# A change to a kernel

A Trainium2 kernel in raw Bass. Each change is traced through the code before it is run; then its result is given, and at the end why.

## The inputs

From the reference program:

~~~python
kernel_name = 'mk_recurrent_d2_jaxref_r8_5c15aa'
~~~

The reference program's inputs, by name, type and shape:

~~~text
L0_attn_hidden_states: float32 [8, 256, 256]
L0_attn_qkv_w: float32 [6144, 256]
L0_attn_out_w: float32 [256, 2048]
L0_attn_gate_w: float32 [2048, 256]
L0_attn_norm_w: float32 [2048]
L0_ffn_weight: int8 [256, 256]
L0_ffn_w_scale: float32 [256, 1]
L0_ffn_bias: float32 [256]
L1_attn_Wq: float32 [256, 256]
L1_attn_bq: float32 [256]
L1_attn_Wk: float32 [256, 256]
L1_attn_bk: float32 [256]
L1_attn_Wv: float32 [256, 256]
L1_attn_bv: float32 [256]
L1_attn_Wo: float32 [256, 256]
L1_attn_bo: float32 [256]
L1_ffn_expert_bias: float32 [8]
L1_ffn_gate_w: float32 [8, 256]
L1_ffn_w1: float32 [8, 128, 256]
L1_ffn_w2: float32 [8, 256, 128]
L1_ffn_w3: float32 [8, 128, 256]
L1_ffn_sw1: float32 [128, 256]
L1_ffn_sw2: float32 [256, 128]
L1_ffn_sw3: float32 [128, 256]
~~~

## The kernel

This version passes the check below. Parts that the changes do not touch are left out, as marked.

~~~python
from contextlib import ExitStack
import concourse.bass as bass
from concourse import mybir
ALU = mybir.AluOpType
ACT = mybir.ActivationFunctionType
AX = mybir.AxisListType
F32 = mybir.dt.float32
F32R = mybir.dt.float32r
F16 = mybir.dt.float16
BF16 = mybir.dt.bfloat16
I8 = mybir.dt.int8
I32 = mybir.dt.int32
U32 = mybir.dt.uint32
P = 128
BATCHES, SEQ, HID = 8, 256, 256
TOK = BATCHES * SEQ
TILES = TOK // P
CH = HID // P
HEADS0, D0 = 32, 64
PAIRS = HEADS0 // 2
GROUP = 512
GROUPS = TOK // GROUP
GT = GROUP // P
COLS = 4 * P
WROW = CH * COLS + HID + 1
STEPS = PAIRS * GROUPS
BODY = 2 * GROUPS
ROUND = 12582912.0
HEADS1, D1 = 16, 16
EXPERTS = 8
EX = EXPERTS + 1
EG = 3
BT = SEQ // P
UNITS = BT * (EX // EG)
QKVR = 3 * HID + EXPERTS
def wait(eng, sem, value):
    if isinstance(value, int) and value <= 0:
        return
    eng.wait_ge(sem, value)
def slopes():
    base = 1.0 / 2.0 ** (8.0 / HEADS0)
    factor = 1.0 - 0 / (32 - 1 + 1e-05) + 1e-05
    return [base ** (h + 1.0) * factor for h in range(HEADS0)]
def build(nc, x_d, w0_d, ffn_w_d, ffn_sc_d, ffn_b_d, wqkv1_d, wo1_d, bq_d, bk_d, bv_d, bo_d,
          ebias_d, w13_d, w2_d, out_d):
    with ExitStack() as keep:
        def ksb(name, shape, dt):
            return keep.enter_context(nc.sbuf_tensor(name, shape, dt))
        bank = [keep.enter_context(nc.psum_tensor(f"bank{i}", [P, 512], F32)) for i in range(8)]
# ... lines 50 to 56 left out
        wqkv_in = keep.enter_context(nc.semaphore("wqkv_in"))
        with ExitStack() as layer0:
            def sb(name, shape, dt):
                return layer0.enter_context(nc.sbuf_tensor(name, shape, dt))
# ... lines 61 to 69 left out
            w0_in = [layer0.enter_context(nc.semaphore(f"w0_in{i}")) for i in range(2)]
# ... lines 71 to 76 left out
def normalise(nc, bank, x, ident, identb, xn_hi, xn_lo, decay, ssq, acc, mv, rstd, wb, w_sc, bias,
              stage, w0_in, wqkv, wqkv_in, x_d, w0_d, ffn_w_d, ffn_sc_d, ffn_b_d, wqkv1_d):
    with ExitStack() as ctx:
        def sb(name, shape, dt):
            return ctx.enter_context(nc.sbuf_tensor(name, shape, dt))
        def sem(name):
            return ctx.enter_context(nc.semaphore(name))
# ... lines 84 to 107 left out
        NG = TILES // 4
        NB = TILES // 2
        EXPS = HEADS0 // NB
        @block.sync
        def _(sp):
            xv = x_d.rearrange("(g t p) d -> g p t d", g=NG, p=P)
            for g in range(NG):
                sp.dma_start(x[:, 4 * g:4 * g + 4, :], xv[g]).then_inc(x_in[g], 16)
            for i in range(2):
                sp.dma_start(stage[i][:], w0_d[i]).then_inc(w0_in[i], 16)
            sp.dma_start(w8[:], ffn_w_d.rearrange("(c p) n -> p c n", p=P)).then_inc(w_in, 16)
            sp.dma_start(w_sc[:], ffn_sc_d).then_inc(w_in, 16)
            sp.dma_start(bias[:], ffn_b_d).then_inc(w_in, 16)
            sp.dma_start(wqkv[:], wqkv1_d.rearrange("(c p) n -> p c n", p=P)).then_inc(wqkv_in, 16)
        @block.gpsimd
        def _(pool):
# ... lines 124 to 140 left out
            for q in range(4):
                pool.wait_ge(decay_exp, (q + 1) * HEADS0 // 4)
                heads = slice(q * HEADS0 // 4, (q + 1) * HEADS0 // 4)
                pool.affine_select(out=decay[:, heads, 0:P], in_=decay[:, heads, 0:P], compare_op=ALU.is_ge,
                                   fill=0.0, base=0, pattern=[[0, HEADS0 // 4], [1, P]], channel_multiplier=-1)\
                    .then_inc(decay_ready, 1)
        @block.vector
        def _(dve):
            def moments(g):
                dve.wait_ge(x_in[g], 16)
                for t in range(4 * g, 4 * g + 4):
                    dve.bn_stats(stats[:, t, :], x[:, t, :]).then_inc(stats_done, 1)
                for t in range(4 * g, 4 * g + 4):
                    dve.wait_ge(stats_done, t + 1)
                    dve.bn_aggr(mv[:, t, :], stats[:, t, :]).then_inc(mv_done, 1)
                dve.wait_ge(mv_done, 4 * g + 4)
                s = slice(4 * g, 4 * g + 4)
                dve.tensor_scalar(var[:, s], mv[:, s, 1], 1e-5, None, ALU.add).then_inc(var_done, 1)
            def centre(g):
                dve.wait_ge(rstd_done, g + 1)
                if g >= 2:
                    dve.wait_ge(xT_done, 2 * g - 2)
                for t in range(4 * g, 4 * g + 4):
                    dve.tensor_scalar(xn[:, t % 8, :], x[:, t, :], mv[:, t, 0:1], rstd[:, t:t + 1],
                                      ALU.subtract, ALU.mult).then_inc(xn_done, 1)
            def low(g):
                for b in range(2 * g, 2 * g + 2):
                    dve.wait_ge(hi_done, b + 1)
                    c = slice(b * SEQ, (b + 1) * SEQ)
                    dve.tensor_tensor(xn_lo[:, :, c], bank[b % 4][:].rearrange("p (c n) -> p c n", c=CH),
                                      xn_hi[:, :, c].bitcast(F32), ALU.subtract).then_inc(lo_done, 1)
            moments(0)
            for g in range(NG):
# ... lines 174 to 182 left out
        def _(act):
            act.wait_ge(dist_ready, 2)
            for b in range(NB):
                for h in range(EXPS * b, EXPS * b + EXPS):
                    act.activation(decay[:, h, :], dist[:], ACT.Exp, scale=-float(slopes()[h]))\
                        .then_inc(decay_exp, 1)
                act.wait_ge(xT_done, b + 1)
                act.activation(xn_hi[:, :, b * SEQ:(b + 1) * SEQ],
                               bank[b % 4][:].rearrange("p (c n) -> p c n", c=CH), ACT.Copy).then_inc(hi_done, 1)
        @block.tensor
        def _(pe):
            pe.wait_ge(idents, 2)
            for b in range(NB):
                pe.wait_ge(xn_done, 2 * b + 2)
                if b >= 4:
                    pe.wait_ge(lo_done, b - 3)
                for m in range(2):
                    for c in range(CH):
                        last = pe.transpose(bank[b % 4][:, c * SEQ + m * P:c * SEQ + (m + 1) * P],
                                            xn[:, (2 * b + m) % 8, c * P:(c + 1) * P], ident[:])
                last.then_inc(xT_done, 1)
def linear_attention(nc, bank, ident, identb, xn_hi, xn_lo, decay, acc, ssq, x, g16, mv, rstd,
                     wb, w_sc, bias, stage, w_in, w0_d):
    with ExitStack() as ctx:
        def sb(name, shape, dt):
            return ctx.enter_context(nc.sbuf_tensor(name, shape, dt))
        def sem(name):
            return ctx.enter_context(nc.semaphore(name))
        w_hi = [sb(f"w_hi{i}", [P, CH, COLS], F32R) for i in range(2)]
        w_lo = [sb(f"w_lo{i}", [P, CH, COLS], F32R) for i in range(2)]
        wo = [sb(f"wo{i}", [P, HID], F32) for i in range(2)]
        wo_hi = [sb(f"wo_hi{i}", [P, HID], F32R) for i in range(2)]
        wo_lo = [sb(f"wo_lo{i}", [P, HID], F32R) for i in range(2)]
        q = sb("q", [P, 2, GROUP], F32)
        k = sb("k", [P, 2, GROUP], F32)
        vT = sb("vT", [P, GROUP], F32)
        v = sb("v", [P, GT, P], F32)
        th = sb("th", [P, 2, GROUP], F32)
        aw = sb("aw", [P, 4, 3 * P], F32)
        gated = sb("gated", [P, GROUP], F32)
        gated_hi = sb("gated_hi", [P, 2, GROUP], F32R)
        gated_lo = sb("gated_lo", [P, 2, GROUP], F32R)
        sq = sb("sq", [P, 2, GROUP], F32)
        mean_now = sb("mean_now", [P, BT], F32)
        rstd_now = sb("rstd_now", [P, BT], F32)
        xq = sb("xq", [P, BT, HID], F32)
        absmax = sb("absmax", [P, BT], F32)
        in_sc = sb("in_sc", [P, BT], F32)
        in_inv = sb("in_inv", [P, BT], F32)
        q16 = sb("q16", [P, BT, HID], BF16)
        qT = sb("qT", [P, CH, SEQ], BF16)
        z = sb("z", [P, BT, HID], F32)
        z16 = sb("z16", [P, BT, HID], F16)
        thz = sb("thz", [P, BT, HID], F32)
        sg16 = sb("sg16", [P, BT, HID], F16)
        w_split = sem("w_split")
        w_hi_done = sem("w_hi_done")
        wo_ready = sem("wo_ready")
        projected = sem("projected")
        activated = sem("activated")
        scored = sem("scored")
        decayed = sem("decayed")
        attended = sem("attended")
        squared = sem("squared")
        ssq_added = sem("ssq_added")
        gated_done = sem("gated_done")
        gated_high = sem("gated_high")
        gated_split = sem("gated_split")
        wo_high = sem("wo_high")
        wo_split = sem("wo_split")
        v_turned = sem("v_turned")
        v_copied = sem("v_copied")
        out_done = sem("out_done")
        int8_step = sem("int8_step")
        q_turned = sem("q_turned")
        linear_done = sem("linear_done")
        z_tanh = sem("z_tanh")
        acc_done = sem("acc_done")
        block = ctx.enter_context(nc.Block())
        LINKS = 13
        def sequence(tensor, b):
            return tensor[:, 2 * b:2 * b + 2] if isinstance(b, int) else tensor[:, bass.ds(2 * b, 2)]
        @block.sync
        def _(sp):
            def load(pair, i):
                wait(sp, w_split, pair - 1)
                wait(sp, wo_ready, pair - 1)
                sp.dma_start(stage[i][:], w0_d[pair]).then_inc(w_in[i], 16)
            with sp.Fori(1, PAIRS // 2) as it:
                load(2 * it, 0)
                load(2 * it + 1, 1)
        @block.gpsimd
        def _(pool):
            def split(pair, i):
                pool.wait_ge(w_hi_done, pair + 1)
                wide = stage[i][:, 0:CH * COLS].rearrange("p (c n) -> p c n", c=CH)
                pool.tensor_tensor(w_lo[i][:], wide, w_hi[i][:].bitcast(F32), ALU.subtract).then_inc(w_split, 1)
            def split_out_weights(pair, i):
                pool.wait_ge(wo_high, pair + 1)
                pool.tensor_tensor(wo_lo[i][:], wo[i][:], wo_hi[i][:].bitcast(F32), ALU.subtract)\
                    .then_inc(wo_split, 1)
            def split_gated(t, s):
                pool.wait_ge(gated_high, t + 1)
                pool.tensor_tensor(gated_lo[:, s % 2, :], gated[:], gated_hi[:, s % 2, :].bitcast(F32),
                                   ALU.subtract).then_inc(gated_split, 1)
            def add_squares(t, s):
                pool.wait_ge(squared, t + 1)
                g = s % GROUPS
                wait(pool, ssq_added, t + 1 - GROUPS)
                pool.tensor_tensor(ssq[:, g * GROUP:(g + 1) * GROUP], ssq[:, g * GROUP:(g + 1) * GROUP],
                                   sq[:, s % 2, :], ALU.add).then_inc(ssq_added, 1)
            def steps(it, last=False):
                for s in range(BODY):
                    add_squares(it * BODY + s, s)
                    split_gated(it * BODY + s, s)
                    if s == 0:
                        split(2 * it + 1, 1)
                    if s == 1:
                        split_out_weights(2 * it + 1, 1)
                    if s == GROUPS and not last:
                        split(2 * it + 2, 0)
                    if s == GROUPS + 1 and not last:
                        split_out_weights(2 * it + 2, 0)
            split(0, 0)
            split_out_weights(0, 0)
            steps(0)
            with pool.Fori(1, STEPS // BODY - 1) as it:
                steps(it)
            steps(STEPS // BODY - 1, True)
        @block.scalar
        def _(act):
            def silu(n, s, what, src, dst):
                act.wait_ge(projected, 4 * n + what + 1)
                act.activation(dst, src, ACT.Silu).then_inc(activated, 1)
            def qkv(n, s):
                silu(n, s, 0, bank[0][:], q[:, s % 2, :])
                silu(n, s, 1, bank[1][:], k[:, s % 2, :])
                silu(n, s, 2, bank[0][:], vT[:])
            def gate(n, s):
                act.wait_ge(projected, 4 * n + 4)
                wait(act, gated_done, n - 1)
                act.activation(th[:, s % 2, :], bank[1][:], ACT.Tanh, scale=0.5).then_inc(activated, 1)
            def high_weights(pair, i, turn):
                wait(act, projected, 4 * GROUPS * (pair - 1))
                act.wait_ge(w_in[i], 16 * (turn + 1))
                act.activation(w_hi[i][:], stage[i][:, 0:CH * COLS].rearrange("p (c n) -> p c n", c=CH),
                               ACT.Copy).then_inc(w_hi_done, 1)
            def high_out_weights(pair, i):
                act.wait_ge(wo_ready, pair + 1)
                wait(act, out_done, 2 * GROUPS * (pair - 1))
                act.activation(wo_hi[i][:], wo[i][:], ACT.Copy).then_inc(wo_high, 1)
            def high_gated(t, s):
                act.wait_ge(gated_done, t + 1)
                wait(act, out_done, 2 * t - 2)
                act.activation(gated_hi[:, s % 2, :], gated[:], ACT.Copy).then_inc(gated_high, 1)
            def square(t, s):
                act.wait_ge(attended, t + 1)
                wait(act, ssq_added, t - 1)
                act.activation(sq[:, s % 2, :], bank[4][:], ACT.Square).then_inc(squared, 1)
            def tanh_z(b):
                act.wait_ge(int8_step, LINKS * b + 12)
                act.activation(thz[:], z16[:], ACT.Tanh, scale=0.5).then_inc(z_tanh, 1)
            def steps(it, last=False):
                for s in range(BODY):
                    t = it * BODY + s
                    more = not (last and s == BODY - 1)
                    if s == 7:
                        tanh_z(it)
                    if s == 0:
                        high_weights(2 * it + 1, 1, it)
                    if s == GROUPS and not last:
                        high_weights(2 * it + 2, 0, it + 1)
                    if more:
                        qkv(t + 1, s + 1)
                    square(t, s)
                    if more:
                        gate(t + 1, s + 1)
                    high_gated(t, s)
                    if s == 0:
                        high_out_weights(2 * it + 1, 1)
                    if s == GROUPS and not last:
                        high_out_weights(2 * it + 2, 0)
            high_weights(0, 0, 0)
# ... lines 366 to 368 left out
            steps(0)
            with act.Fori(1, STEPS // BODY - 1) as it:
                steps(it)
            steps(STEPS // BODY - 1, True)
        @block.vector
        def _(dve):
            def out_weights(pair, i, turn):
                wait(dve, wo_split, pair - 1)
                dve.wait_ge(w_in[i], 16 * (turn + 1))
                dve.tensor_scalar(wo[i][:], stage[i][:, CH * COLS:CH * COLS + HID],
                                  stage[i][:, WROW - 1:WROW], 0.5, ALU.mult, ALU.mult).then_inc(wo_ready, 1)
            def decays(t, j, pair):
                dve.wait_ge(scored, 4 * t + j + 1)
                head = 2 * pair + j % 2
                dve.tensor_tensor(aw[:, j, 0:2 * P], bank[2 + j % 2][:, 0:2 * P], decay[:, head, :], ALU.mult)
                dve.tensor_tensor(aw[:, j, 2 * P:3 * P], bank[2 + j % 2][:, 2 * P:3 * P],
                                  decay[:, head, 0:P], ALU.mult).then_inc(decayed, 1)
            def copy_v(n):
                dve.wait_ge(v_turned, n + 1)
                dve.tensor_copy(v[:].rearrange("p t n -> p (t n)"), bank[7][:]).then_inc(v_copied, 1)
            def gates(t, s):
                dve.wait_ge(squared, t + 1)
                dve.wait_ge(activated, 4 * t + 4)
                wait(dve, gated_split, t)
                dve.scalar_tensor_tensor(gated[:], th[:, s % 2, :], 1.0, bank[4][:], ALU.add, ALU.mult)\
                    .then_inc(gated_done, 1)
            def accumulate(t, s, u):
                dve.wait_ge(out_done, 2 * t + u + 1)
                wait(dve, acc_done, 2 * (t - GROUPS) + u + 1)
                m = GT * (s % GROUPS) + 2 * u
                part = acc[:, m:m + 2, :].rearrange("p t n -> p (t n)")
                dve.tensor_tensor(part, bank[5 + u][:], part, ALU.add).then_inc(acc_done, 1)
            def int8_layer(b, s):
                k = LINKS * b
                def link(n):
                    dve.wait_ge(int8_step, k + n)
                if s == 0:
                    dve.tensor_copy(mean_now[:], sequence(mv, b)[:, :, 0]).then_inc(int8_step, 1)
                    dve.tensor_copy(rstd_now[:], sequence(rstd, b)).then_inc(int8_step, 1)
                if s == 1:
                    link(2)
                    for m in range(BT):
                        last = dve.tensor_scalar(xq[:, m, :], sequence(x, b)[:, m, :], mean_now[:, m:m + 1],
                                                 rstd_now[:, m:m + 1], ALU.subtract, ALU.mult)
                    last.then_inc(int8_step, 1)
                if s == 2:
                    link(3)
                    dve.tensor_reduce(absmax[:], xq[:], AX.X, ALU.max, apply_absolute_value=True)\
                        .then_inc(int8_step, 1)
                    link(4)
                    dve.tensor_scalar(in_sc[:], absmax[:], 1e-7, 1.0 / 127.0, ALU.max, ALU.mult)\
                        .then_inc(int8_step, 1)
                    link(5)
                    dve.reciprocal(in_inv[:], in_sc[:]).then_inc(int8_step, 1)
                if s == 3:
                    link(6)
                    for m in range(BT):
                        last = dve.tensor_scalar(xq[:, m, :], xq[:, m, :], in_inv[:, m:m + 1], ROUND,
                                                 ALU.mult, ALU.add)
                    last.then_inc(int8_step, 1)
                    link(7)
                    dve.tensor_scalar(xq[:], xq[:], ROUND + 127.0, ROUND - 128.0, ALU.min, ALU.max)\
                        .then_inc(int8_step, 1)
                if s == 4:
                    link(8)
                    dve.tensor_scalar(q16[:], xq[:], -ROUND, None, ALU.add).then_inc(int8_step, 1)
                if s == 5:
                    dve.wait_ge(q_turned, b + 1)
                    dve.tensor_copy(qT[:], bank[7][:, 0:HID].bitcast(BF16).rearrange("p (c n) -> p c n", c=CH))\
                        .then_inc(int8_step, 1)
                if s == 6:
                    dve.wait_ge(linear_done, b + 1)
                    for m in range(BT):
                        last = dve.scalar_tensor_tensor(z[:, m, :], bank[7][:, m * HID:(m + 1) * HID],
                                                        in_sc[:, m:m + 1], w_sc[:], ALU.mult, ALU.mult)
                    last.then_inc(int8_step, 1)
                    link(11)
                    for m in range(BT):
                        last = dve.tensor_tensor(z16[:, m, :], z[:, m, :], bias[:], ALU.add)
                    last.then_inc(int8_step, 1)
                if s == 7:
                    dve.wait_ge(z_tanh, b + 1)
                    dve.tensor_scalar(sg16[:], thz[:], 0.5, 0.5, ALU.mult, ALU.add).then_inc(int8_step, 1)
                    link(13)
                    dve.tensor_tensor(sequence(g16, b), z16[:], sg16[:], ALU.mult)
            def steps(it, last=False):
                for s in range(BODY):
                    t = it * BODY + s
                    for j in range(4):
                        decays(t, j, 2 * it + s // GROUPS)
                    for u in range(2):
                        if s or not isinstance(it, int) or it:
                            accumulate(t - 1, s + BODY - 1, u)
                    int8_layer(it, s)
                    gates(t, s)
                    if not (last and s == BODY - 1):
                        copy_v(t + 1)
                    if s == 0:
                        out_weights(2 * it + 1, 1, it)
                    if s == GROUPS and not last:
                        out_weights(2 * it + 2, 0, it + 1)
            out_weights(0, 0, 0)
            copy_v(0)
            steps(0)
            with dve.Fori(1, STEPS // BODY - 1) as it:
                steps(it)
            steps(STEPS // BODY - 1, True)
            for u in range(2):
                accumulate(STEPS - 1, BODY - 1, u)
        @block.tensor
        def _(pe):
            def columns(n, s, what, out):
                i, g = (s // GROUPS) % 2, s % GROUPS
                toks = slice(g * GROUP, (g + 1) * GROUP)
                cols = slice(what * P, (what + 1) * P)
                for c in range(CH):
                    for a, b in ((w_hi, xn_hi), (w_hi, xn_lo), (w_lo, xn_hi)):
                        last = pe.matmul(out, a[i][:, c, cols], b[:, c, toks],
                                         start=(c == 0 and a is w_hi and b is xn_hi),
                                         stop=(c == CH - 1 and a is w_lo))
                last.then_inc(projected, 1)
            def query(n, s, pair):
                pe.wait_ge(w_split, pair + 1)
                wait(pe, activated, 4 * n - 1)
                columns(n, s, 0, bank[0][:])
            def key(n, s):
                wait(pe, activated, 4 * n)
                columns(n, s, 1, bank[1][:])
            def value(n, s):
                pe.wait_ge(activated, 4 * n + 1)
                columns(n, s, 2, bank[0][:])
            def turn_value(n, s, b):
                pe.wait_ge(activated, 4 * n + 3)
                wait(pe, v_copied, n)
                if s in (6, 7):
                    pe.wait_ge(int8_step, LINKS * b + 4 + s)
                for m in range(GT):
                    last = pe.transpose(bank[7][:, m * P:(m + 1) * P], vT[:, m * P:(m + 1) * P], ident[:])
                last.then_inc(v_turned, 1)
            def gate(n, s):
                pe.wait_ge(activated, 4 * n + 2)
                columns(n, s, 3, bank[1][:])
            def scores(t, s, j):
                pe.wait_ge(activated, 4 * t + 2)
                wait(pe, decayed, 4 * t + j - 1)
                b, r = (j // 2) * SEQ, slice(D0 * (j % 2), D0 * (j % 2 + 1))
                out = bank[2 + j % 2]
                pe.matmul(out[:, 0:2 * P], k[r, s % 2, b:b + P], q[r, s % 2, b:b + SEQ], start=True, stop=True)
                pe.matmul(out[:, 2 * P:3 * P], k[r, s % 2, b + P:b + SEQ], q[r, s % 2, b + P:b + SEQ],
                          start=True, stop=True).then_inc(scored, 1)
            def attend(t, s):
                pe.wait_ge(decayed, 4 * t + 4)
                pe.wait_ge(v_copied, t + 1)
                wait(pe, gated_done, t)
                wait(pe, squared, t)
                for b in range(2):
                    for tile in range(2):
                        for h in range(2):
                            r = slice(D0 * h, D0 * (h + 1))
                            cols = aw[:, 2 * b + h, 0:2 * P] if tile == 0 else aw[:, 2 * b + h, 2 * P:3 * P]
                            last = pe.matmul(bank[4][r, b * SEQ + tile * P:(b + 1) * SEQ], v[:, 2 * b + tile, r],
                                             cols, start=(tile == 0), stop=(tile == 1))
                last.then_inc(attended, 1)
            def turn_quantised(b):
                pe.wait_ge(int8_step, LINKS * b + 9)
                pe.wait_ge(v_copied, BODY * b + 6)
                for m in range(BT):
                    for c in range(CH):
                        last = pe.transpose(bank[7][:].bitcast(BF16)[:, c * SEQ + m * P:c * SEQ + (m + 1) * P],
                                            q16[:, m, c * P:(c + 1) * P], identb[:])
                last.then_inc(q_turned, 1)
            def linear(b):
                pe.wait_ge(int8_step, LINKS * b + 10)
                pe.wait_ge(v_copied, BODY * b + 7)
                for m in range(BT):
                    for c in range(CH):
                        last = pe.matmul(bank[7][:, m * HID:(m + 1) * HID], qT[:, c, m * P:(m + 1) * P],
                                         wb[:, c, :], start=(c == 0), stop=(c == CH - 1))
                last.then_inc(linear_done, 1)
            def back(t, s, pair):
                i = (s // GROUPS) % 2
                pe.wait_ge(gated_split, t + 1)
                pe.wait_ge(wo_split, pair + 1)
                for u in range(2):
                    wait(pe, acc_done, 2 * t + u - 1)
                    for m in range(2):
                        toks = slice((2 * u + m) * P, (2 * u + m + 1) * P)
                        for a, b in ((gated_hi, wo_hi), (gated_hi, wo_lo), (gated_lo, wo_hi)):
                            last = pe.matmul(bank[5 + u][:, m * HID:(m + 1) * HID], a[:, s % 2, toks], b[i][:],
                                             start=(a is gated_hi and b is wo_hi), stop=(a is gated_lo))
                    last.then_inc(out_done, 1)
            def steps(it, last=False):
                for s in range(BODY):
                    t = it * BODY + s
                    more = not (last and s == BODY - 1)
                    scores(t, s, 0)
                    scores(t, s, 1)
                    if more:
                        query(t + 1, s + 1, 2 * it + (s + 1) // GROUPS)
                    scores(t, s, 2)
                    scores(t, s, 3)
                    if s or not isinstance(it, int) or it:
                        back(t - 1, s + BODY - 1, 2 * it + (s - 1) // GROUPS)
                    if more:
                        key(t + 1, s + 1)
                        value(t + 1, s + 1)
                    if s == 5:
                        turn_quantised(it)
                    if s == 6:
                        linear(it)
                    attend(t, s)
                    if more:
                        turn_value(t + 1, s + 1, it)
                        gate(t + 1, s + 1)
# ... lines 583 to 587 left out
            steps(0)
            with pe.Fori(1, STEPS // BODY - 1) as it:
                steps(it)
            steps(STEPS // BODY - 1, True)
            back(STEPS - 1, BODY - 1, PAIRS - 1)
ORDER = [4 * k + i for k in range(HEADS1 // 4) for i in (0, 2, 1, 3)]
SLOTS = len(ORDER)
def score_bank(n):
    return 1 + (1 if n == SLOTS - 1 else n % 3)
def score_bank_before(n):
    return {0: -4, 1: -1, 2: -2, SLOTS - 1: SLOTS - 3}.get(n, n - 3)
def layer_one(nc, bank, x, acc, ssq, g16, ident, identb, wqkv, wqkv_in, wo_d, bq_d, bk_d, bv_d, bo_d,
              ebias_d, w13_d, w2_d, out_d):
    ctx = ExitStack()
    def sb(name, shape, dt):
        return ctx.enter_context(nc.sbuf_tensor(name, shape, dt))
    def sem(name):
        return ctx.enter_context(nc.semaphore(name))
    GE = EG * P
    HH = HEADS1 // 2
# ... lines 608 to 635 left out
    one = sb("one", [P, 1, 1], F32)
# ... lines 637 to 704 left out
    scored = sem("scored1")
# ... lines 706 to 731 left out
    ROUTE = 13
    def program(eng, prologue, body, tail):
        prologue()
        body(0, first=True)
        with eng.Fori(1, BATCHES - 1) as b:
            body(b)
        body(BATCHES - 1, last=True)
        tail(BATCHES - 1)
    def sequence(tensor, b):
        return tensor[:, 2 * b:2 * b + 2] if isinstance(b, int) else tensor[:, bass.ds(2 * b, 2)]
    def unit(u):
        return u // (UNITS // BT), u % (UNITS // BT)
    @block.sync
    def _(sp):
        def store(b):
            sp.wait_ge(xo_done, b + 1)
            sp.dma_start(out_d.rearrange("(b t p) d -> b p t d", b=BATCHES, p=P)[b], xo[:]).then_inc(stored, 16)
# ... lines 749 to 762 left out
    def _(pool):
        def constants():
            pool.memset(half[:], -0.5).then_inc(consts, 1)
            pool.memset(causal[:], 0.0).then_inc(consts, 1)
            pool.iota(row_i[:], pattern=[[0, 2]], base=0, channel_multiplier=1).then_inc(consts, 1)
            pool.iota(number[:], pattern=[[1, EXPERTS]], base=0, channel_multiplier=0).then_inc(consts, 1)
            pool.wait_ge(consts, 4)
            pool.affine_select(out=causal[:].rearrange("p (i n) -> p i n", i=2),
                               in_=causal[:].rearrange("p (i n) -> p i n", i=2), compare_op=ALU.is_ge,
                               fill=-1e30, base=0, pattern=[[0, 2], [-1, P]], channel_multiplier=1)\
                .then_inc(consts, 1)
        def split_experts(g):
            pool.wait_ge(w13_high, g + 1)
            pool.tensor_tensor(w13_lo[:, g].rearrange("p c i n -> p (c i n)"),
                               w13[:, g].rearrange("p c i n -> p (c i n)"),
                               w13_hi[:, g].bitcast(F32).rearrange("p c i n -> p (c i n)"), ALU.subtract)\
                .then_inc(w13_split, 1)
        def add_branch(b):
            pool.wait_ge(branch_done, b + 1)
            pool.tensor_tensor(sequence(x, b), sequence(x, b), branch[:], ALU.add).then_inc(x1_done, 1)
        def power(b):
            pool.wait_ge(var_done, b + 1)
            pool.tensor_tensor(rstd[:], var[:], half[:, 0:BT], ALU.pow).then_inc(rstd_done, 1)
        def late_values(b):
            pool.wait_ge(v_read, 2 * b + 2)
            wait(pool, pv_done, b)
            for t in range(BT):
                for m in range(2):
                    last = pool.tensor_tensor(
                        vm[:, t, HH // 2:HH, m, m * D1:(m + 1) * D1],
                        v_late[:, t].rearrange("p (q m) d -> p q m d", m=2)[:, :, m, :],
                        bv[:, HH * D1:HID].rearrange("p (q m d) -> p q m d", q=HH // 2, m=2)[:, :, m, :], ALU.add)
            last.then_inc(v_late_done, 1)
        def spread_sums(b, f):
            pool.wait_ge(inverted, 2 * b + f + 1)
            wait(pool, rsum_turned, b)
            heads = slice(f * HH, (f + 1) * HH)
            for t in range(BT):
                wide = rinv[:, t, heads].rearrange("p (h o) -> p h o", o=1).to_broadcast([P, HH, D1])
                last = pool.tensor_tensor(rsum[:, t, heads, :], wide, one[:].to_broadcast([P, HH, D1]), ALU.mult)
            last.then_inc(rsum_done, 1)
        def add(b):
            pool.wait_ge(prod_done, b + 1)
            wait(pool, stored, 16 * b)
            pool.tensor_tensor(xo[:], sequence(x, b), prod[:].rearrange("p (t n) -> p t n", t=BT), ALU.add)\
                .then_inc(xo_done, 1)
        def body(b, first=False, last=False):
            late_values(b)
            if not first:
                add(b - 1)
            if not last:
                add_branch(b + 1)
                power(b + 1)
            spread_sums(b, 0)
            spread_sums(b, 1)
        def prologue():
            constants()
            pool.wait_ge(ms_done, 1)
            pool.tensor_tensor(rms[:], ms[:], half[:], ALU.pow).then_inc(rms_done, 1)
            add_branch(0)
            power(0)
            for g in range(EX // EG):
                split_experts(g)
        program(pool, prologue, body, add)
    @block.vector
    def _(dve):
# ... lines 829 to 845 left out
        def split_qkv():
            dve.wait_ge(wqkv_high, 1)
            dve.tensor_tensor(wqkv_lo[:], wqkv[:], wqkv_hi[:].bitcast(F32), ALU.subtract).then_inc(wqkv_split, 1)
        def squares():
            dve.wait_ge(ms_sum, 1)
            dve.tensor_scalar(ms[:], bank[0][:, 0:TILES], 1.0 / (HEADS0 * D0), 1e-5, ALU.mult, ALU.add)\
                .then_inc(ms_done, 1)
        def layer0_branch(b):
            if isinstance(b, int) and b == 0:
                dve.wait_ge(rms_done, 1)
            dve.tensor_copy(rms_now[:], sequence(rms, b)).then_inc(rms_now_done, 1)
            dve.wait_ge(rms_now_done, b + 1)
            wait(dve, x1_done, b)
            for m in range(BT):
                last = dve.scalar_tensor_tensor(branch[:, m, :], sequence(acc, b)[:, m, :], rms_now[:, m:m + 1],
                                                sequence(g16, b)[:, m, :], ALU.mult, ALU.mult)
            last.then_inc(branch_done, 1)
        def moments(b):
            xt = sequence(x, b)
            dve.wait_ge(x1_done, b + 1)
            dve.memset(tick[:], 0.0)
            for m in range(BT):
                dve.bn_stats(stats[:, m, :], xt[:, m, :]).then_inc(stats_done, 1)
            dve.wait_ge(stats_done, BT * b + BT)
            dve.memset(tick[:], 0.0)
            for m in range(BT):
                dve.bn_aggr(mv[:, m, :], stats[:, m, :]).then_inc(mv_done, 1)
            dve.wait_ge(mv_done, BT * b + BT)
            dve.tensor_scalar(var[:], mv[:, :, 1], 1e-5, None, ALU.add).then_inc(var_done, 1)
        def centre(b):
            xt = sequence(x, b)
            dve.wait_ge(rstd_done, b + 1)
            for m in range(BT):
                dve.tensor_scalar(xn[:, m, :], xt[:, m, :], mv[:, m, 0:1], rstd[:, m:m + 1],
                                  ALU.subtract, ALU.mult).then_inc(xn_done, 1)
        def low_x(b):
            dve.wait_ge(hi_done, b + 1)
            dve.tensor_tensor(xl[:].rearrange("p c n -> p (c n)"), bank[0][:],
                              xh[:].bitcast(F32).rearrange("p c n -> p (c n)"), ALU.subtract).then_inc(lo_done, 1)
        def queries(b, c):
            dve.wait_ge(qk_proj, 2 * b + c + 1)
            for m in range(2):
                last = dve.tensor_scalar(qm[:, m, c, :], bank[7][:, 0:SEQ], par[:, m:m + 1],
                                         bqm[:, m, c:c + 1], ALU.mult, ALU.add)
            last.then_inc(q_done, 1)
        def values(b, t):
            src = bank[6 * t]
            dve.wait_ge(v_proj, 2 * b + t + 1)
            wait(dve, v_late_done, b)
            for m in range(2):
                dve.tensor_tensor(vm[:, t, 0:HH // 2, m, m * D1:(m + 1) * D1],
                                  src[:, 0:HH * D1].rearrange("p (q m d) -> p q m d", q=HH // 2, m=2)[:, :, m, :],
                                  bv[:, 0:HH * D1].rearrange("p (q m d) -> p q m d", q=HH // 2, m=2)[:, :, m, :],
                                  ALU.add)
            dve.tensor_copy(v_late[:, t].rearrange("p h d -> p (h d)"), src[:, HH * D1:HID]).then_inc(v_read, 1)
        def head_max(b, n):
            dve.wait_ge(scored, SLOTS * b + n + 1)
            s = bank[score_bank(n)]
            dve.tensor_reduce(nmax[:, n, 1:2], s[:, 0:2 * P], AX.X, ALU.max, negate=True)
            dve.tensor_reduce(nmax[:, n, 0:1], s[:, 2 * P:3 * P], AX.X, ALU.max, negate=True).then_inc(max_done, 1)
        def copy_turn(b, n):
            dve.wait_ge(turned, SLOTS * b + n + 1)
            dve.tensor_copy(probT[:, n % 4, :], bank[4][:, 0:3 * P]).then_inc(turn_copied, 1)
        def invert_sums(b, f):
            dve.wait_ge(exp_done, SLOTS * b + HH * (f + 1))
            wait(dve, rsum_done, 2 * b - 1 + f)
            heads = slice(f * HH, (f + 1) * HH)
            dve.reciprocal(rinv[:, :, heads], sums[:, :, heads]).then_inc(inverted, 1)
        def scale_heads(b):
            dve.wait_ge(rsum_turned, b + 1)
            dve.wait_ge(oS_done, b + 1)
            dve.tensor_tensor(oT[:].rearrange("p c n -> p (c n)"), bank[0][:], oS[:], ALU.mult).then_inc(oT_done, 1)
        def hidden_tanh(b, u):
            dve.wait_ge(tanh_done, UNITS * b + u + 1)
            dve.scalar_tensor_tensor(tu[:], th[:], 1.0, bank[7][:, 0:GE], ALU.add, ALU.mult).then_inc(tu_done, 1)
        def hidden(b, u):
            t, g = unit(u)
            dve.wait_ge(tu_done, UNITS * b + u + 1)
            dve.wait_ge(w3_done, UNITS * b + u + 1)
            for e in range(EG):
                c = slice(e * P, (e + 1) * P)
                last = dve.scalar_tensor_tensor(hh[:, c], tu[:, c], half_s2[:, t, g * EG + e:g * EG + e + 1],
                                                bank[6][:, c], ALU.mult, ALU.mult)
            last.then_inc(h_done, 1)
        def gate(b):
            dve.wait_ge(thy_done, b + 1)
            dve.scalar_tensor_tensor(gy[:], thy[:], 1.0, bank[6][:], ALU.add, ALU.mult).then_inc(gy_done, 1)
        def finish(b):
            if isinstance(b, int) and b == 0:
                dve.wait_ge(w2_in, 48)
            dve.wait_ge(wo_done, b + 1)
            for t in range(BT):
                last = dve.tensor_tensor(s1[:, t], bank[0][:, t * HID:(t + 1) * HID], bo[:], ALU.add)
            last.then_inc(s1_done, 1)
            dve.wait_ge(s1_done, b + 1)
            dve.wait_ge(gy_done, b + 1)
            wait(dve, xo_done, b)
            dve.scalar_tensor_tensor(prod[:], s1[:].rearrange("p t n -> p (t n)"), 0.5, gy[:],
                                     ALU.mult, ALU.mult).then_inc(prod_done, 1)
        def router_scores(b):
            r0 = ROUTE * b
            def link(n):
                dve.wait_ge(route, r0 + n)
# ... lines 949 to 979 left out
        def prologue():
# ... lines 981 to 993 left out
            router_scores(0)
        def body(b, first=False, last=False):
            for n in range(SLOTS):
                if n % 2 == 1:
# ... lines 998 to 1033 left out
        def tail(b):
            scale_heads(b)
            finish(b)
        program(dve, prologue, body, tail)
    @block.scalar
    def _(act):
        def high_qkv():
            act.wait_ge(wqkv_in, 16)
            act.activation(wqkv_hi[:], wqkv[:], ACT.Copy).then_inc(wqkv_high, 1)
        def high_experts(g):
            act.wait_ge(w13_in[g], 16)
            act.activation(w13_hi[:, g].rearrange("p c i n -> p (c i n)"),
                           w13[:, g].rearrange("p c i n -> p (c i n)"), ACT.Copy).then_inc(w13_high, 1)
        def high_x(b):
            act.wait_ge(xT_done, b + 1)
            act.activation(xh[:].rearrange("p c n -> p (c n)"), bank[0][:], ACT.Copy).then_inc(hi_done, 1)
        def keys(b, c):
            act.wait_ge(q_done, 2 * b + c + 1)
            act.activation(kT[:, c, :], bank[7][:, SEQ:2 * SEQ], ACT.Identity, bias=bk[:, c:c + 1])\
                .then_inc(k_done, 1)
        def router_exp(b, t):
            act.wait_ge(v_read, 2 * b + t + 1)
            act.activation(en[:, t, :], bank[6 * t][:, HID:HID + EXPERTS], ACT.Exp, scale=-1.0).then_inc(en_done, 1)
        def exps(b, n):
            act.wait_ge(max_done, SLOTS * b + n + 1)
            wait(act, turned, SLOTS * b + n - 3)
            if n in (0, HH):
                wait(act, inverted, 2 * b - 1 + n // HH)
            s, h = bank[score_bank(n)], ORDER[n]
            act.activation(prob[:, n % 4, 0:2 * P], s[:, 0:2 * P], ACT.Exp, bias=nmax[:, n, 1:2],
                           accum_out=sums[:, 1, h:h + 1])
            act.activation(prob[:, n % 4, 2 * P:3 * P], s[:, 2 * P:3 * P], ACT.Exp, bias=nmax[:, n, 0:1],
                           accum_out=sums[:, 0, h:h + 1]).then_inc(exp_done, 1)
        def tanhs(b, u):
            t, g = unit(u)
            act.wait_ge(w1_done, UNITS * b + u + 1)
            act.wait_ge(route, ROUTE * b + ROUTE)
            wait(act, tu_done, UNITS * b + u)
            for e in range(EG):
                c = slice(e * P, (e + 1) * P)
                last = act.activation(th[:, c], bank[7][:, c], ACT.Tanh,
                                      scale=half_s[:, t, g * EG + e:g * EG + e + 1])
            last.then_inc(tanh_done, 1)
        def copy_hidden(b, u):
            t, g = unit(u)
            act.wait_ge(h_turned, UNITS * b + u + 1)
            act.activation(hT[:, t, g * EG:(g + 1) * EG, :].rearrange("p e n -> p (e n)"), bank[6][:, 0:GE],
                           ACT.Copy).then_inc(h_copied, 1)
        def copy_heads(b):
            act.wait_ge(pv_done, b + 1)
            wait(act, oT_done, b)
            act.activation(oS[:], bank[5][:], ACT.Copy).then_inc(oS_done, 1)
        def gate(b):
            act.wait_ge(y_done, b + 1)
            act.activation(thy[:], bank[6][:], ACT.Tanh, scale=0.5).then_inc(thy_done, 1)
        def prologue():
            high_qkv()
            high_x(0)
            high_experts(0)
            keys(0, 0)
            router_exp(0, 0)
            keys(0, 1)
            router_exp(0, 1)
            exps(0, 0)
            exps(0, 1)
            for g in range(1, EX // EG):
                high_experts(g)
        def body(b, first=False, last=False):
            for n in range(SLOTS):
                if n == 0 and not first:
# ... lines 1104 to 1124 left out
    def _(pe):
        def three(out, a_hi, a_lo, b_hi, b_lo, first, last):
            pe.matmul(out, a_hi, b_hi, start=first, stop=False)
            pe.matmul(out, a_hi, b_lo, start=False, stop=False)
            return pe.matmul(out, a_lo, b_hi, start=False, stop=last)
        def turn_x(b):
            pe.wait_ge(xn_done, BT * b + BT)
            wait(pe, s1_done, b - 1)
            for m in range(BT):
                for c in range(CH):
                    last = pe.transpose(bank[0][:, c * SEQ + m * P:c * SEQ + (m + 1) * P],
                                        xn[:, m, c * P:(c + 1) * P], ident[:])
            last.then_inc(xT_done, 1)
# ... lines 1138 to 1150 left out
        def project_v(b, t):
            if t == 0:
                pe.wait_ge(lo_done, b + 1)
            else:
                wait(pe, h_copied, UNITS * b)
            for c in range(CH):
                s = slice(t * P, (t + 1) * P)
                last = three(bank[6 * t][:, 0:HID + EXPERTS], xh[:, c, s], xl[:, c, s],
                             wqkv_hi[:, c, 2 * HID:QKVR], wqkv_lo[:, c, 2 * HID:QKVR], c == 0, c == CH - 1)
            last.then_inc(v_proj, 1)
        def scores(b, n):
            if n % HH == 0:
                pe.wait_ge(q_done, 2 * b + n // HH + 1)
                pe.wait_ge(k_done, 2 * b + n // HH + 1)
            wait(pe, exp_done, SLOTS * b + score_bank_before(n) + 1)
            h = ORDER[n]
            c, r = h // HH, slice(32 * (h % HH // 2), 32 * (h % HH // 2) + 32)
            out = bank[score_bank(n)]
            pe.matmul(out[:, 0:2 * P], qm[r, h % 2, c, P:SEQ], kT[r, c, :], start=True, stop=False)
            pe.matmul(out[:, 2 * P:3 * P], qm[r, h % 2, c, 0:P], kT[r, c, 0:P], start=False, stop=False)
            pe.matmul(out[:, P:3 * P], identb[:], causal[:], start=False, stop=True).then_inc(scored, 1)
        def turn(b, n):
            pe.wait_ge(exp_done, SLOTS * b + n + 1)
            wait(pe, turn_copied, SLOTS * b + n)
            for to, block in ((0, 2), (1, 0), (2, 1)):
                last = pe.transpose(bank[4][:, to * P:(to + 1) * P], prob[:, n % 4, block * P:(block + 1) * P],
                                    ident[:])
            last.then_inc(turned, 1)
# ... lines 1179 to 1216 left out
        def turn_hidden(b, u):
            pe.wait_ge(h_done, UNITS * b + u + 1)
            for e in range(EG):
                last = pe.transpose(bank[6][:, e * P:(e + 1) * P], hh[:, e * P:(e + 1) * P], ident[:])
            last.then_inc(h_turned, 1)
        def experts_sum(b, t, last):
            pe.wait_ge(h_copied, UNITS * b + UNITS)
            if isinstance(b, int) and b == 0:
                pe.wait_ge(w2_in, 48)
            if t == 0 and not last:
                pe.wait_ge(v_read, 2 * b + 4)
                pe.wait_ge(en_done, 2 * b + 4)
            for e in range(EX):
                last = pe.matmul(bank[6][:, t * HID:(t + 1) * HID], hT[:, t, e, :], w2[:, e, :],
                                 start=(e == 0), stop=(e == EX - 1))
            if t == BT - 1:
                last.then_inc(y_done, 1)
        def turn_sums(b):
            pe.wait_ge(rsum_done, 2 * b + 2)
            if isinstance(b, int) and b == BATCHES - 1:
                pe.wait_ge(s1_done, b)
            else:
                pe.wait_ge(v_read, 2 * b + 3)
                pe.wait_ge(en_done, 2 * b + 3)
            for m in range(BT):
                for c in range(CH):
                    last = pe.transpose(bank[0][:, c * SEQ + m * P:c * SEQ + (m + 1) * P],
                                        rsum[:, m, c * HH:(c + 1) * HH, :].rearrange("p h d -> p (h d)"), ident[:])
            last.then_inc(rsum_turned, 1)
        def project_out(b):
            pe.wait_ge(oT_done, b + 1)
            for t in range(BT):
                for c in range(CH):
                    last = pe.matmul(bank[0][:, t * HID:(t + 1) * HID], oT[:, c, t * P:(t + 1) * P], wo[:, c, :],
                                     start=(c == 0), stop=(c == CH - 1))
            last.then_inc(wo_done, 1)
        def prologue():
# ... lines 1254 to 1265 left out
            scores(0, 1)
        def body(b, first=False, last=False):
            for n in range(SLOTS):
                if n + 2 < SLOTS:
# ... lines 1270 to 1297 left out
        def tail(b):
            turn_sums(b)
            project_out(b)
        program(pe, prologue, body, tail)
    ctx.close()
def kernel(**inputs):
# ... lines 1304 to 1306 left out
    a = {n: np.asarray(v) for n, v in inputs.items()}
    def rows(name):
        v = a[name].reshape(1, -1)
        return np.broadcast_to(v, (P, v.shape[1]))
# ... lines 1311 to 1338 left out
    for name, v in arrays.items():
        v = np.ascontiguousarray(v)
        given[f"in_{name}"] = v
        args.append(nc.dram_tensor(f"in_{name}", v.shape, mybir.dt.from_np(v.dtype), kind="ExternalInput").ap())
    args.append(nc.dram_tensor("out_0", (TOK, HID), F32, kind="ExternalOutput").ap())
# ... lines 1344 to 1347 left out
~~~

## The check

Each version is built for the chip and then run in the instruction-level simulator with its race detector on. The run must end, and the outputs must be finite and agree with the reference within bounds. A version can fail by a data race, a semaphore race, a deadlock, NaN or inf, wrong values, a read of memory that it has not written, or a refusal by the build. The simulator fills memory that was never written with NaN and refuses most reads of bytes that still belong to an earlier tile. The race detector takes semaphore waits and drains, with what follows from them, as order. Queue order serves between TensorE's matmuls and transposes, except in the row-tile case below; on another engine it does not order a compute instruction's write after an earlier compute instruction's read, whatever the distance. It also counts as data races, when nothing orders them, two engines on one PSUM bank and 32-partition quadrant, reads included; two matmuls from different row tiles of one tiling mode into one bank and quadrant; and two Pool instructions in which different Q7 cores both read or both write the same 16 partitions, the cores being counted from each operand's start partition. A wait on an engine's compute instruction covers its earlier compute instructions. Most reads of SBUF or PSUM bytes last written under another tensor's name are refused, padding included.

## Change 1, to the kernel above

~~~diff
--- before.py
+++ after.py
@@ -213,8 +213,11 @@
         wo = [sb(f"wo{i}", [P, HID], F32) for i in range(2)]
         wo_hi = [sb(f"wo_hi{i}", [P, HID], F32R) for i in range(2)]
         wo_lo = [sb(f"wo_lo{i}", [P, HID], F32R) for i in range(2)]
-        q = sb("q", [P, 2, GROUP], F32)
-        k = sb("k", [P, 2, GROUP], F32)
+        q = sb("q", [P, GROUP], F32)
+        k = sb("k", [P, GROUP], F32)
+        q_parts = [sb(f"q_parts{h}", [P, GROUP], F32R) for h in range(2)]
+        k_twice = [sb(f"k_twice{h}", [P, GROUP], F32R) for h in range(2)]
+        k_lo = sb("k_lo", [P, GROUP], F32R)
         vT = sb("vT", [P, GROUP], F32)
         v = sb("v", [P, GT, P], F32)
         th = sb("th", [P, 2, GROUP], F32)
@@ -231,15 +234,19 @@
         in_inv = sb("in_inv", [P, BT], F32)
         q16 = sb("q16", [P, BT, HID], BF16)
         qT = sb("qT", [P, CH, SEQ], BF16)
-        z = sb("z", [P, BT, HID], F32)
+        z = xq
         z16 = sb("z16", [P, BT, HID], F16)
-        thz = sb("thz", [P, BT, HID], F32)
+        thz = z
         sg16 = sb("sg16", [P, BT, HID], F16)
         w_split = sem("w_split")
         w_hi_done = sem("w_hi_done")
         wo_ready = sem("wo_ready")
         projected = sem("projected")
         activated = sem("activated")
+        q_high = sem("q_high")
+        q_low = sem("q_low")
+        k_high = sem("k_high")
+        k_low = sem("k_low")
         scored = sem("scored")
         decayed = sem("decayed")
         attended = sem("attended")
@@ -260,6 +267,8 @@
         acc_done = sem("acc_done")
         block = ctx.enter_context(nc.Block())
         LINKS = 13
+        def rows(h):
+            return slice(h * D0, (h + 1) * D0)
         def sequence(tensor, b):
             return tensor[:, 2 * b:2 * b + 2] if isinstance(b, int) else tensor[:, bass.ds(2 * b, 2)]
         @block.sync
@@ -315,8 +324,20 @@
                 act.wait_ge(projected, 4 * n + what + 1)
                 act.activation(dst, src, ACT.Silu).then_inc(activated, 1)
             def qkv(n, s):
-                silu(n, s, 0, bank[0][:], q[:, s % 2, :])
-                silu(n, s, 1, bank[1][:], k[:, s % 2, :])
+                wait(act, q_low, n)
+                silu(n, s, 0, bank[0][:], q[:])
+                act.wait_ge(activated, 4 * n + 1)
+                wait(act, scored, 4 * n)
+                for h in range(2):
+                    last = act.activation(q_parts[h][rows(h)], q[rows(h)], ACT.Copy)
+                last.then_inc(q_high, 1)
+                wait(act, k_low, n)
+                silu(n, s, 1, bank[1][:], k[:])
+                act.wait_ge(activated, 4 * n + 2)
+                for h in range(2):
+                    act.activation(k_twice[h][rows(h)], k[rows(h)], ACT.Copy)
+                    last = act.activation(k_twice[h][rows(1 - h)], k[rows(h)], ACT.Copy)
+                last.then_inc(k_high, 1)
                 silu(n, s, 2, bank[0][:], vT[:])
             def gate(n, s):
                 act.wait_ge(projected, 4 * n + 4)
@@ -383,6 +404,19 @@
                 dve.tensor_tensor(aw[:, j, 0:2 * P], bank[2 + j % 2][:, 0:2 * P], decay[:, head, :], ALU.mult)
                 dve.tensor_tensor(aw[:, j, 2 * P:3 * P], bank[2 + j % 2][:, 2 * P:3 * P],
                                   decay[:, head, 0:P], ALU.mult).then_inc(decayed, 1)
+            def low_queries(n):
+                dve.wait_ge(q_high, n + 1)
+                for h in range(2):
+                    last = dve.tensor_tensor(q_parts[h][rows(1 - h)], q[rows(h)], q_parts[h][rows(h)].bitcast(F32),
+                                             ALU.subtract)
+                last.then_inc(q_low, 1)
+            def low_keys(n):
+                dve.wait_ge(k_high, n + 1)
+                wait(dve, scored, 4 * n)
+                for h in range(2):
+                    last = dve.tensor_tensor(k_lo[rows(h)], k[rows(h)], k_twice[h][rows(h)].bitcast(F32),
+                                             ALU.subtract)
+                last.then_inc(k_low, 1)
             def copy_v(n):
                 dve.wait_ge(v_turned, n + 1)
                 dve.tensor_copy(v[:].rearrange("p t n -> p (t n)"), bank[7][:]).then_inc(v_copied, 1)
@@ -456,10 +490,14 @@
                     t = it * BODY + s
                     for j in range(4):
                         decays(t, j, 2 * it + s // GROUPS)
+                    if not (last and s == BODY - 1):
+                        low_queries(t + 1)
                     for u in range(2):
                         if s or not isinstance(it, int) or it:
                             accumulate(t - 1, s + BODY - 1, u)
                     int8_layer(it, s)
+                    if not (last and s == BODY - 1):
+                        low_keys(t + 1)
                     gates(t, s)
                     if not (last and s == BODY - 1):
                         copy_v(t + 1)
@@ -468,6 +506,8 @@
                     if s == GROUPS and not last:
                         out_weights(2 * it + 2, 0, it + 1)
             out_weights(0, 0, 0)
+            low_queries(0)
+            low_keys(0)
             copy_v(0)
             steps(0)
             with dve.Fori(1, STEPS // BODY - 1) as it:
@@ -509,13 +549,18 @@
                 pe.wait_ge(activated, 4 * n + 2)
                 columns(n, s, 3, bank[1][:])
             def scores(t, s, j):
-                pe.wait_ge(activated, 4 * t + 2)
+                pe.wait_ge(q_low, t + 1)
+                pe.wait_ge(k_low, t + 1)
                 wait(pe, decayed, 4 * t + j - 1)
-                b, r = (j // 2) * SEQ, slice(D0 * (j % 2), D0 * (j % 2 + 1))
-                out = bank[2 + j % 2]
-                pe.matmul(out[:, 0:2 * P], k[r, s % 2, b:b + P], q[r, s % 2, b:b + SEQ], start=True, stop=True)
-                pe.matmul(out[:, 2 * P:3 * P], k[r, s % 2, b + P:b + SEQ], q[r, s % 2, b + P:b + SEQ],
-                          start=True, stop=True).then_inc(scored, 1)
+                b, h = (j // 2) * SEQ, j % 2
+                out = bank[2 + h]
+                for o, keys, n in ((0, b, SEQ), (SEQ, b + P, P)):
+                    queries = slice(b + SEQ - n, b + SEQ)
+                    pe.matmul(out[:, o:o + n], k_twice[h][:, keys:keys + P], q_parts[h][:, queries],
+                              start=True, stop=False)
+                    last = pe.matmul(out[:, o:o + n], k_lo[rows(h), keys:keys + P], q_parts[h][rows(h), queries],
+                                     start=False, stop=True)
+                last.then_inc(scored, 1)
             def attend(t, s):
                 pe.wait_ge(decayed, 4 * t + 4)
                 pe.wait_ge(v_copied, t + 1)
~~~

### Trace

1. Hunks in order.
 - Buffers: `q`, `k` shrink from `[P, 2, GROUP]` to `[P, GROUP]`; new F32R `q_parts[0..1]`, `k_twice[0..1]`, `k_lo`.
 - `z = xq` and `thz = z`: three names, one tensor.
 - Semaphores `q_high`, `q_low`, `k_high`, `k_low`; helper `rows(h)`.
 - ACT `qkv`: waits and six half-height copies added.
 - DVE: `low_queries`, `low_keys` added, called in `steps` and before `copy_v(0)`.
 - PE `scores`: waits replaced, four matmuls per call, banks 2 and 3.

2. Space. Removed: 4096 B from `q` and `k`, 4096 B from `z` and `thz`. Added: five tensors of 2048 B, 10240 B. Net growth is 2048 B per partition. The layer's total cannot be formed exactly because lines 50 to 76 are left out. The visible arguments give roughly 135 KB outside `linear_attention` and 72 KB inside, about 202 KiB against the roughly 208 KiB that the Trainium skill's SBUF page calls usable. Nothing printed exceeds it.

3. Does the alias `z = xq` lose a value? For b=0, `xq` is written at links 3, 7 and 8, and last read by `q16`, which raises `int8_step` to 9. `turn_quantised` waits for 9, `linear` waits for 10, and DVE writes `z` only after `dve.wait_ge(linear_done, b + 1)`. The read precedes the write by semaphores. No later code reads the old `xq`; `in_sc` is separate.

4. Alias `thz`. `z16` reads `z` and raises 12; ACT's `tanh_z` waits for `LINKS * b + 12`, then writes `thz` from `z16`. DVE's `sg16` waits for `z_tanh` b+1 and raises 13. In the next sequence, `link(2)` waits for 13(b+1)+2, which covers the increment at 13, before `xq` is rewritten. Same handle and same dtype, so no name or type clash.

5. Arithmetic of `scores`. For h=0: `q_parts[0]` holds rounded q in rows 0:64 and the remainder in 64:128; `k_twice[0]` holds rounded k of head 0 in both halves. The K=128 product is k_hi·q_hi + k_hi·q_lo. The second matmul adds `k_lo[rows(h)]` times `q_parts[h][rows(h)]`, k_lo·q_hi. Only lo·lo is missing, as in `columns`. For h=1 the halves swap: `q_parts[1][rows(1)]` is high and `rows(0)` low. Correct.

6. Slices: `(0, b, SEQ)` gives queries b to b+256 into columns 0:256; `(SEQ, b + P, P)` gives queries b+128 to b+256 into 256:384 with keys from b+128. These equal the old ranges. The inner `n` is local.

7. Accumulation: does the second `start=True` spoil the first group? It clears bits over the bank, not data, and columns 0:256 have already received their `stop` matmul. Next comes the K=64 matmul on columns 256:384, whose bits the preceding matmul has set. The sum is whole.

8. Row tiles: into bank 2 go K=128 and K=64 from partition 0; into bank 3, K=128 and K=64 from partition 64. The K=64 row tile of a bank never changes, since the bank is 2 + h. The other matmul uses the full array, another tiling mode, so the listed conflict of different row tiles of one mode is not met. The TensorE page states that matmuls complete in program order, which carries the accumulation.

9. Operand legality. DVE inputs `q[rows(h)]` and `q_parts[h][rows(h)]` start in the same quadrant; likewise `k` and `k_twice`. This avoids the hang on differing quadrants. Outputs go to the opposite half in `low_queries` and in one ACT copy, with 64 partitions starting at 0 or 64. The VectorE page treats the output start quadrant separately from the inputs'; the Trainium skill does not list a ban on such a shift. Matmul operands are F32R written as F32R; both sides of each matmul share their partitions.

10. Reuse of `q`. For n=5, ACT waits `q_low` ≥ 5, which is `low_queries(4)`; that waited for `q_high` 5, after ACT's copies of n=4. So both kinds of reader are finished before the Silu. The copies then wait `activated` ≥ 4n+1 = 21; four increments per n (q, k, v, gate) make 21 exactly q of n=5. At n=0 the integer waits of zero are skipped.

11. Reuse of `q_parts`. `wait(act, scored, 4 * n)`, 20 at n=5, means all four scores of steps 0 to 4 are complete. DVE writes the low half only after `q_high` n+1, which follows. The DVE read of the old high half is covered by `q_low` ≥ n.

12. Reuse of `k`, `k_twice`, `k_lo`. ACT waits `k_low` ≥ n before the Silu, then `activated` ≥ 4n+2. `k_low` n covers `low_keys(n-1)`, which followed ACT's copies through `k_high`. PE's reads of `k_twice` are covered by the earlier `scored` wait on the same ACT stream. `low_keys` itself waits `scored` 4n before writing `k_lo`.

13. PE's new waits: `q_low` t+1 covers ACT's high half through `q_high`; `k_low` t+1 covers `k_twice` through `k_high`. The removed `activated` 4t+2 guarded only `q` and `k`, which PE no longer reads; the banks 0 and 1 guards stay in `query`, `key`, `value` and `gate`. Banks 2 and 3 keep `decayed` 4t+j-1, the count of the previous score in that bank.

14. Does a cycle arise? Take t=5. PE: scores(5,0..1), query(6), scores(5,2..3), back(4), key(6), value(6). ACT `qkv(6)` needs query(6), then `scored` 24, reached after PE's fourth score; DVE's decays feed that. ACT raises `q_high` 7, DVE runs `low_queries(6)`, then accumulates after back(4). key(6) needs `activated` 24, the gate of step 5, already issued in ACT's step 4. ACT's k Silu needs `k_low` 6, from DVE's step 4. No wait points forward.

15. The int8 waits ahead of `low_keys`. At s=5 DVE waits `q_turned`; PE reaches `turn_quantised` after value(6), which needs only `activated` for q of 6. At s=6, PE similarly reaches `linear` after value(7), which needs only `activated` for q of 7. At s=7 ACT runs `tanh_z` first, on 12 from DVE's s=6. ACT's k work does not need the DVE's `low_keys` of the same step. Then `gates(t)` waits `squared`, which follows `qkv(t+1)` and attend(t). Closed.

16. First and last trips. DVE runs `low_queries(0)` and `low_keys(0)` before `copy_v(0)`. The ACT and PE prologues (lines 366 to 368 and 583 to 587) are left out; `steps(0)` starts at `qkv(1)`, so n=0 must be handled there. In the last body at s=7 DVE skips both calls, as ACT skips `qkv` and PE `query`. Totals are 64 increments on each side. Middle trips use the same offsets with it as a loop value.

17. Weighing: no fault found. The riskiest new access is ACT's rewrite of the now single `q_parts` while PE may still read it, closed by `wait(act, scored, 4 * n)`. Remaining doubt lies in unprinted allocations and the cross-half operands. The forecast is that the version passes.

Verdict before the run: it passes the check (chance of passing: 82 in 100).

### Result

The version passed the check.

## Why change 1 passed

A near version failed with a data race:

~~~text
RaceCondition: Serialization hazard (Pool instruction with Q7 core 4 reading SBUF partitions 64-79 then Pool instruction with Q7 core 0 reading SBUF partitions 64-79): the earlier instruction is Pool instruction #24 and engine Pool is only synchronized with Pool instructions through #23 when the current instruction issues; two Q7 cores both reading, or both writing, the same 16 SBUF partitions at the same time can corrupt data and hang the Pool engine (seen on trn2 hardware). Make the Pool engine wait for the earlier instruction's completion before it issues the current one.
Earlier instruction:
[cut]
~~~

From that version to this one:

~~~diff
--- before.py
+++ after.py
@@ -295,11 +295,4 @@
                 pool.tensor_tensor(gated_lo[:, s % 2, :], gated[:], gated_hi[:, s % 2, :].bitcast(F32),
                                    ALU.subtract).then_inc(gated_split, 1)
-            def low_keys(n):
-                pool.wait_ge(k_high, n + 1)
-                wait(pool, scored, 4 * n)
-                for h in range(2):
-                    last = pool.tensor_tensor(k_lo[rows(h)], k[rows(h)], k_twice[h][rows(h)].bitcast(F32),
-                                              ALU.subtract)
-                last.then_inc(k_low, 1)
             def add_squares(t, s):
                 pool.wait_ge(squared, t + 1)
@@ -310,6 +303,4 @@
             def steps(it, last=False):
                 for s in range(BODY):
-                    if not (last and s == BODY - 1):
-                        low_keys(it * BODY + s + 1)
                     add_squares(it * BODY + s, s)
                     split_gated(it * BODY + s, s)
@@ -324,5 +315,4 @@
             split(0, 0)
             split_out_weights(0, 0)
-            low_keys(0)
             steps(0)
             with pool.Fori(1, STEPS // BODY - 1) as it:
@@ -421,4 +411,11 @@
                                              ALU.subtract)
                 last.then_inc(q_low, 1)
+            def low_keys(n):
+                dve.wait_ge(k_high, n + 1)
+                wait(dve, scored, 4 * n)
+                for h in range(2):
+                    last = dve.tensor_tensor(k_lo[rows(h)], k[rows(h)], k_twice[h][rows(h)].bitcast(F32),
+                                             ALU.subtract)
+                last.then_inc(k_low, 1)
             def copy_v(n):
                 dve.wait_ge(v_turned, n + 1)
@@ -500,4 +497,6 @@
                             accumulate(t - 1, s + BODY - 1, u)
                     int8_layer(it, s)
+                    if not (last and s == BODY - 1):
+                        low_keys(t + 1)
                     gates(t, s)
                     if not (last and s == BODY - 1):
@@ -509,4 +508,5 @@
             out_weights(0, 0, 0)
             low_queries(0)
+            low_keys(0)
             copy_v(0)
             steps(0)
~~~

The place where this could most easily have broken is the engine of the half-height key subtraction. `low_keys` issues one subtract per head, and the second starts at partition 64: `k[rows(h)]` with h=1. Here it runs on VectorE as `dve.tensor_tensor(k_lo[rows(h)], ...)`, which has no Q7 cores.

The near version had the same two subtracts as `pool.tensor_tensor`. The rule comes from the message and the stated check: Q7 cores are counted from the operand's start partition, and two Pool instructions in which different cores both read the same 16 partitions need a wait or an explicit drain between them. An operand starting at 64 puts core 0 on partitions 64-79; a full-height Pool operand puts core 4 there. The message names exactly that pair of cores.

Which full-height instruction was #24 is cut. It is likely `split_out_weights(0, 0)`, which preceded `low_keys(0)`. `k_high` follows a projection that needs `w_split`, so it orders `split(0, 0)` but not `split_out_weights(0, 0)`, which agrees with synchronisation through #23.

In the passing version the Pool subtracts and adds printed in `linear_attention` all cover 128 partitions from 0, so core numbers agree. The data order is kept by `dve.wait_ge(k_high, n + 1)` and `wait(dve, scored, 4 * n)`.

The trace in hindsight. The forecast was right. Steps 10 to 12 decided it: at n=5 the waits `q_low` 5, `activated` 21, `scored` 20 and `k_low` 5 order every reuse of the single buffers. Recounted: net growth 10240 - 8192 = 2048 B, and 64 increments of `q_low` and of `k_low`.

Step 9 noted outputs "starting at 0 or 64" on the DVE and ACT; the near version shows that an input operand starting at 64 on Pool fails when neither a completion wait nor a drain separates it from an earlier full-height Pool instruction that reads the same partitions.

Steps 2 and 16 rested partly on left-out allocations and prologues. The run settles those for the build and simulator, along with step 9's cross-half operands; behaviour on the chip was not run.

To carry over. When a subtraction is split into partition halves, check which engine runs it: on Pool, an operand starting at partition 64 gives 64-79 to core 0 while a full-height neighbour gives them to core 4, so if both read or both write them, a completion wait or an explicit drain is needed between the two.
